# A change to a kernel

A Trainium2 kernel in raw Bass. Each change is traced through the code before it is run; then its result is given, and at the end why.

## The inputs

The reference program's inputs, by name, type and shape:

~~~text
x: float32 [6250, 256]
src: int32 [206250]
dst: int32 [206250]
edge_weight1: float32 [206250, 1]
L0_gnn_Wq: float32 [256, 256]
L0_gnn_bq: float32 [256]
L0_gnn_Wk: float32 [256, 256]
L0_gnn_bk: float32 [256]
L0_gnn_Wv: float32 [256, 256]
L0_gnn_bv: float32 [256]
L0_gnn_Wo: float32 [256, 256]
L0_gnn_bo: float32 [256]
L0_mix_w_qkv: float32 [1536, 256]
L0_mix_w_out: float32 [256, 512]
L0_mix_b_out: float32 [256]
L0_ffn_gate_w: float32 [256, 8]
L0_ffn_gate_b: float32 [8]
L0_ffn_w1: float32 [8, 256, 1024]
L0_ffn_b1: float32 [8, 1024]
L0_ffn_w2: float32 [8, 1024, 256]
L0_ffn_b2: float32 [8, 256]
~~~

## The kernel

This version passes the check below. Parts that the changes do not touch are left out, as marked.

~~~python
import concourse.bass as bass
from concourse import mybir
from contextlib import ExitStack
N = 6250
NT = 49
NP = NT * 128
E = 206250
NB = 1612
NBP = 1664
EP = NBP * 128
D = 256
H = 8
C = 977
CP = 1024
CE = 978
J = 8
RING = 6
ROW = 520
BLK = 64
MB = 72
TW = 5
HR = 258
XW = 514
BATCHES = ((0, 1), (1, 2), (2, 4), (4, 6), (6, 7))
AHEAD = 35
MIX = 16
AUX = 8
CH = 300
QI = 320
WIDE = 50 * QI + 4 * J * ROW
ROW_WAITS = (10, 10, 10, 8)
EPS = 1e-5
BIG = 1e30
class Sem:
    def __init__(self, handle):
        self.h = handle
        self.n = 0
    def inc(self, ins, k=1):
        ins.then_inc(self.h, k)
        self.n += k
        return (self, self.n)
class Waits:
    def __init__(self):
        self.seen = {}
    def __call__(self, eng, *tokens):
        for tok in tokens:
            if tok is None:
                continue
            s, v = tok
            key = (id(eng), id(s))
            if self.seen.get(key, 0) < v:
                eng.wait_ge(s.h, v)
                self.seen[key] = v
def gps_layer_kernel(nc, x, src, dst, wall, ball, wmix, wqm, wout, wo, bo, b_out, gate_w, gate_b, w1, b1, w2, b2, out):
    f32 = mybir.dt.float32
    bf16 = mybir.dt.bfloat16
    f32r = mybir.dt.float32r
    i32 = mybir.dt.int32
    i16 = mybir.dt.int16
    u16 = mybir.dt.uint16
    ALU = mybir.AluOpType
    ACT = mybir.ActivationFunctionType
    AX = mybir.AxisListType
    V, S, T, G, Y = nc.vector, nc.scalar, nc.tensor, nc.gpsimd, nc.sync
    ctx = ExitStack()
    with ctx:
        sems = {}
        def sem(name):
            sems[name] = Sem(ctx.enter_context(nc.semaphore(name)))
            return sems[name]
        A = ctx.enter_context(nc.sbuf_tensor("arena", [128, 53008 - WIDE], f32))
        with nc.sbuf_tensor("halves", [128, WIDE], f32r) as HL:
            pass
        R12 = ctx.enter_context(nc.sbuf_tensor("wide", [128, WIDE], f32))
        top = [0]
        def take(n):
            top[0] += n
            assert top[0] <= 53008 - WIDE, top[0]
            return A[:, top[0] - n:top[0]]
        def r3(ap, b):
            return ap.rearrange("p (a b) -> p a b", b=b)
        def dram(name, shape, dt=f32):
            return nc.dram_tensor(name, shape, dt, kind="Internal").ap()
        ps = [ctx.enter_context(nc.psum_tensor(f"ps{i}", [128, 512], f32)) for i in range(8)]
        kv_d = dram("kv_d", [NP, ROW])
        q_d = dram("q_d", [NP, QI])
        dst_d = dram("dst_d", [NBP, 128], i32)
        src_d = dram("src_d", [NBP, 128], i32)
        xn_d = dram("xn_d", [NP, D])
        base_d = dram("base_d", [NP, D])
        at_d = dram("at_d", [NP, D])
        hb_d = dram("hb_d", [H * CP, HR])
        sv, sa, sp, sg = sem("sv"), sem("sa"), sem("sp"), sem("sg")
        wait = Waits()
        def v(ins):
            return sv.inc(ins)
        def a(ins):
            return sa.inc(ins)
        def g(ins):
            return sg.inc(ins)
        def dma(eng, o, i, s, **kw):
            return s.inc(eng.dma_start(o, i, **kw), 16)
        def product(o, pairs, first=True, last=True):
            for i, (l, r) in enumerate(pairs):
                m = T.matmul(o, l, r, start=(first and i == 0), stop=(last and i == len(pairs) - 1))
            return m
        R0 = take(12544)
        R1 = R12[:, 0:50 * QI]
        R2 = R12[:, 50 * QI:WIDE]
        R3 = take(3848 + TW * (CH + 2) // 2)
        IDX = R12[:, WIDE - 3200:WIDE]
        xnT = R0.rearrange("p (t k n) -> p t k n", k=2, n=128)
        some = A[:, top[0]:top[0] + 264]
        finite = A[:, top[0]:top[0] + 512]
# ... lines 115 to 118 left out
        M = r3(M_flat, 256)
# ... lines 120 to 145 left out
        def temp(n):
            pre[0] += n
            assert pre[0] <= 2048
            return R3[:, pre[0] - n:pre[0]]
# ... lines 150 to 177 left out
        v(V.tensor_scalar(out=ident128, in0=ident, scalar1=128.0, scalar2=None, op0=ALU.mult))
# ... lines 179 to 181 left out
        v(V.tensor_scalar(out=valid, in0=e0, scalar1=float(N - 48 * 128), scalar2=None, op0=ALU.is_lt))
        v(V.tensor_scalar(out=e1, in0=e0, scalar1=1.0, scalar2=None, op0=ALU.is_equal))
        v(V.tensor_copy(pidx, e0))
        v(V.tensor_scalar(out=big49, in0=e0, scalar1=float(NT), scalar2=1000.0, op0=ALU.is_equal, op1=ALU.mult))
# ... lines 186 to 189 left out
        def load_x(grp, q=Y):
            b = grp % 3
            if grp < 6:
                r = x[grp * 896:(grp + 1) * 896, :].rearrange("(t p) d -> p t d", p=128)
                return dma(q, xbuf[b], r, s_x[b])
            r = x[grp * 896:grp * 896 + 768, :].rearrange("(t p) d -> p t d", p=128)
            dma(q, xbuf[b][:, 0:6, :], r, s_x[b])
            return dma(q, xbuf[b][0:N - 48 * 128, 6, :], x[48 * 128:N, :], s_x[b])
        t_x = {0: load_x(0, S)}
        s_w = sem("s_w")
        W = r3(R2[:, 0:1536], 768)
        bal = R2[:, 1536:2304]
        wmx = r3(R2[:, 2304:4352], 1024)
# ... lines 203 to 238 left out
        st = take(42)
        mv = take(14)
        rs, nmr = take(7), temp(7)
        def spread(xt, js):
            for i in js:
                last = v(V.bn_stats(st[:, 6 * i:6 * i + 6], xt[:, i, :]))
            wait(V, last)
            for i in js:
                v(V.bn_aggr(mv[:, 2 * i:2 * i + 2], st[:, 6 * i:6 * i + 6]))
        def inverse_root(o, i, eps=None):
            wait(S, a(S.activation(o, i, ACT.Ln, bias=epsc if eps is None else eps)))
            return a(S.activation(o, o, ACT.Exp, scale=-0.5))
        def root(n):
            wait(S, (sv, sv.n))
            return inverse_root(rs[:, 0:n], r3(mv, 2)[:, 0:n, 1])
        def center(xt, i, o=None):
            wait(V, (sv, sv.n))
            o = xt if o is None else o
            return v(V.tensor_scalar(out=o[:, i, :], in0=xt[:, i, :], scalar1=mv[:, 2 * i:2 * i + 1],
                                     scalar2=rs[:, i:i + 1], op0=ALU.subtract, op1=ALU.mult))
        def norm(xt, n, o=None):
            spread(xt, range(n))
            wait(V, root(n))
            for i in range(n):
                last = center(xt, i, o)
            return last
# ... lines 265 to 321 left out
        QUARTERS = [(0, 13), (13, 26), (26, 39), (39, 50)]
        more = [None]
        t_kv = []
        def pump(n=1):
            for _ in range(n):
                if more[0] is not None and next(more[0], "end") == "end":
                    more[0] = None
        s_rows = [sem(f"s_row{i}") for i in range(4)]
        t_rows = []
        def take_rows(t_blk):
            wait(G, t_blk, t_ed)
            for q, (c0, c1) in enumerate(QUARTERS):
                for c in range(c0, c1):
                    t = s_rows[q].inc(G.indirect_dma_start(out=rows[:, c, :], out_offset=None, in_=dst_d,
                                                           in_offset=bass.IndirectOffsetOnAxis(ap=blki[:, c:c + 1], axis=0)), 16)
                t_rows.append(t)
        def take_own(t_rp):
            wait(G, t_rp, t_src)
            for c in range(NT):
                t_own = s_ix.inc(G.indirect_dma_start(out=own[c // 32][:, c % 32, :], out_offset=None, in_=src_d,
                                                      in_offset=bass.IndirectOffsetOnAxis(ap=rpc[:, c:c + 1], axis=1)), 16)
            return t_own
        def keep_own(t_own):
            wait(Y, t_own)
            ids_of = q_d.rearrange("(p c) d -> p c d", c=NT)
            dma(Y, ids_of[:, 0:32, 256:QI], own[0].bitcast(f32), s_own)
            t_own_.append(dma(Y, ids_of[:, 32:NT, 256:QI], own[1].bitcast(f32), s_own))
        def ranks():
# ... lines 350 to 396 left out
            wait(V, t)
            v(V.tensor_tensor(part_f[:, 0:NT], start_[:, 0:NT], part_f[:, 0:NT], ALU.subtract))
            wait(T, t)
            t_base = sp.inc(T.matmul(ps[7][:, 0:1], tri, start_[:, NT - 1:NT], start=True, stop=True))
            yield
            yield
# ... lines 403 to 418 left out
            for q in range(14):
                if q < 13:
                    b = ps[5 + 2 * (q % 2)]
                    wait(T, read.get(q - 2))
                    for i in range(min(4, NT - 4 * q)):
                        c = 4 * q + i
                        T.matmul(b[:, i * 128:(i + 1) * 128], start_hi[:, c:c + 1].to_broadcast([128, 128]), ident128, start=True, stop=False)
                        T.matmul(b[:, i * 128:(i + 1) * 128], start_lo[:, c:c + 1].to_broadcast([128, 128]), identb, start=False, stop=False)
                        m = T.matmul(b[:, i * 128:(i + 1) * 128], trib, OHc[:, c, :], start=False, stop=True)
                    made[q] = sp.inc(m)
                if q >= 1:
                    u = q - 1
# ... lines 431 to 444 left out
            wait(V, t)
            for c0, c1 in QUARTERS:
                c1 = min(c1, NT)
                t = v(V.tensor_tensor(low[:, c0:c1, :], iota.unsqueeze(1).to_broadcast([128, c1 - c0, 128]),
                                      rest[:, c0:c1].unsqueeze(2).to_broadcast([128, c1 - c0, 128]), ALU.is_equal))
                yield
            found, sorted_ = {}, ps[7]
            def spread_values(q):
                c0, c1 = QUARTERS[q]
                c1 = min(c1, NT)
                n = c1 - c0
                wait(V, (sv, sv.n))
                t = v(V.tensor_tensor(high[:, 0:n, :], iota[:, 0:NT].unsqueeze(1).to_broadcast([128, n, NT]),
                                      part_f[:, c0:c1].unsqueeze(2).to_broadcast([128, n, NT]), ALU.is_equal))
                wait(V, t, found.get(q - 2))
                spread_to[q] = v(V.tensor_tensor(spreadv[q % 2][:, 0:n, :, :], high[:, 0:n, :].unsqueeze(2).to_broadcast([128, n, 3, NT]),
                                                 vals[:, c0:c1, :].unsqueeze(3).to_broadcast([128, n, 3, NT]), ALU.mult))
                yield
            def place(q):
                c0, c1 = QUARTERS[q]
                c1 = min(c1, NT)
                wait(T, spread_to[q])
                for c in range(c0, c1):
                    m = T.matmul(sorted_[:, 0:3 * NT], low[:, c, :], spreadv[q % 2][:, c - c0, :, :].rearrange("p c n -> p (c n)"),
                                 start=(c == 0), stop=(c == NT - 1))
                    if c - c0 == (c1 - c0) // 2:
                        sp.inc(m)
                        yield
                found[q] = sp.inc(m)
            keep_own(t_own)
            spread_to = {}
            for q in range(5):
                if q < 4:
                    yield from spread_values(q)
                if q > 0:
                    yield from place(q - 1)
                    yield
            yield
            yield
            yield from tables(found[3], r3(sorted_[:, 0:3 * NT], NT))
        qi = r3(R1, QI)
        qs = qi[:, :, 0:256]
        own = [r3(R2[:, 4352:6400], BLK).bitcast(i32), r3(R3[:, 2048:2048 + (NT - 32) * BLK], BLK).bitcast(i32)]
        s_ix, s_own, s_q, s_q0 = sem("s_ix"), sem("s_own"), sem("s_q"), sem("s_q0")
        t_own_ = []
        maskT = R3[:, 2048:2048 + (NT + 1) * MB // 2].bitcast(bf16).rearrange("p (t c j) -> p t c j", c=BLK // J, j=J + 1)
        rpc = temp(50).bitcast(i32)
        ind = temp(CH)
        nth = R3[:, 32:32 + CH]
        nrow, last_, few = R3[0:1, 2560:2560 + CH], R3[0:1, 2976:2976 + CH + 4], R3[0:1, 3400:3400 + NT]
        spot = R3[0:1, 2048:2048 + CH]
        tabC = R3[0:1, 3848:3848 + TW * (CH + 2) // 2].bitcast(i16).rearrange("p (c w) -> p c w", w=TW)
        tabF = R3[0:1, 3848:3848 + TW * (CH + 2) // 2].bitcast(u16)
        t_rg = [None]
        def tables(t_tb, digit):
            t = v(V.memset(degS, 0.0))
            v(V.memset(rpS, float(E)))
            fx, fy = sml[0][:, 0:NT], sml[2][:, 0:NT]
            wait(V, t_tb, t, (sv, sv.n))
            v(V.tensor_copy(fx, digit[:, 0, :]))
            v(V.tensor_copy(rpS[:, 0:NT], digit[:, 1, :]))
            v(V.tensor_copy(degS[:, 0:NT], digit[:, 2, :]))
            wait(V, (sv, sv.n))
            t_ds = v(V.tensor_copy(permS[:, 0:NT], fx))
            wait(V, t_h0, *t_own_)
            t_q49 = v(V.memset(qi[:, NT, :], 0.0))
            wait(G, t_q49, t_ds, *t_own_, *t_qs)
            for c in range(NT):
                (s_q0 if c < RING else s_q).inc(G.indirect_dma_start(out=qi[:, c, :], out_offset=None, in_=q_d,
                                                                     in_offset=bass.IndirectOffsetOnAxis(ap=permS[:, c:c + 1], axis=0)), 16)
            yield
            wait(T, t_ds)
            t = sp.inc(T.transpose(ps[5][0:50, 0:128], degS, ident))
            yield
            yield
            wait(V, t)
            mxd = sml[2]
            mtmp = sml[0]
            t = v(V.tensor_reduce(mxd[0:50, 0:1], ps[5][0:50, 0:128], AX.X, ALU.max))
            wait(V, t)
            t = v(V.tensor_scalar(out=mxd[0:50, 1:2], in0=mxd[0:50, 0:1], scalar1=float(J - 1), scalar2=float(J), op0=ALU.add, op1=ALU.max))
            wait(V, t)
            t = v(V.tensor_copy(mxd[0:50, 2:3].bitcast(i32), mxd[0:50, 1:2]))
# ... lines 528 to 536 left out
            T.matmul(ps[5][0:1, 128:178], mxd[0:50, 4:5], ident[0:50, 0:50], start=True, stop=True)
            t = sp.inc(T.matmul(ps[5][0:50, 192:193], tri[0:50, 0:50], mxd[0:50, 5:6], start=True, stop=True))
            t_i = v(V.tensor_copy(nth[:, 0:128], iota))
            for i in range(1, 3):
# ... lines 541 to 549 left out
            t = v(V.tensor_tensor(pe, pf, mxd[0:50, 5:6], ALU.add))
            v(V.scalar_tensor_tensor(out=cf[:, 0:1], in0=pf, scalar=-8.0, in1=mxd[0:50, 6:7], op0=ALU.mult, op1=ALU.subtract))
            v(V.tensor_scalar(out=cf[:, 2:3], in0=pidx[0:50, :], scalar1=-64.0, scalar2=None, op0=ALU.mult))
            v(V.tensor_scalar(out=cf[:, 1:2], in0=pidx[0:50, :], scalar1=-64.0, scalar2=None, op0=ALU.mult))
# ... lines 554 to 558 left out
            v(V.scalar_tensor_tensor(out=cf[:, 1:2], in0=pf, scalar=8.0, in1=cf[:, 1:2], op0=ALU.mult, op1=ALU.add))
            t = v(V.scalar_tensor_tensor(out=ind[0:50, :], in0=nth[0:50, :], scalar=pe, in1=ind[0:50, :], op0=ALU.is_ge, op1=ALU.subtract))
            wait(T, t)
            made_ = []
            for i in range(3):
                made_.append(sp.inc(T.matmul(ps[5 + i][0:1, 0:CH], cf[:, i:i + 1], ind[0:50, :], start=True, stop=True)))
            v(V.tensor_scalar(out=mtmp[0:1, 0:NT], in0=mtmp[0:1, 0:NT], scalar1=0.0, scalar2=None, op0=ALU.max))
            wait(V, (sv, sv.n))
            v(V.tensor_copy(nsl[0:1, 0:NT], mtmp[0:1, 0:NT]))
# ... lines 568 to 572 left out
            wait(T, t)
            made_.append(sp.inc(T.matmul(ps[5][0:1, 0:CH], cf[:, 3:4], ind[0:50, :], start=True, stop=True)))
            wait(V, t, made_[1])
            v(V.memset(last_[:, 0:4], 0.0))
            v(V.tensor_scalar(out=nrow, in0=nrow, scalar1=0.0, scalar2=8.0, op0=ALU.max, op1=ALU.min))
            t = v(V.scalar_tensor_tensor(out=spot, in0=nth[0:1, :], scalar=8.0, in1=ps[6][0:1, 0:CH], op0=ALU.mult, op1=ALU.add))
            wait(V, t)
# ... lines 580 to 604 left out
            t = v(V.tensor_scalar(out=mtmp[0:1, 50:51], in0=mtmp[0:1, 50:51], scalar1=float((MIX + 3 + AUX) * RING - RING - 1),
                                  scalar2=float(RING + 1), op0=ALU.max, op1=ALU.add))
            wait(V, t)
            t = v(V.tensor_scalar(out=mtmp[0:1, 51:52], in0=mtmp[0:1, 50:51], scalar1=65536 // RING + 1.0, scalar2=None, op0=ALU.mult))
            wait(V, t)
            t = v(V.tensor_copy(mtmp[0:1, 52:53].bitcast(i32), mtmp[0:1, 51:52]))
            wait(V, t)
            t_rg[0] = v(V.tensor_scalar(out=nsl[0:1, 62:63], in0=mtmp[0:1, 52:53].bitcast(i32), scalar1=16, scalar2=None, op0=ALU.arith_shift_right))
            yield
            wait(V, t_h0)
            v(V.memset(maskT[:, :, :, J], 0.0))
            t_nch = v(V.tensor_tensor(maskT[:, :, :, 0:J],
                                      r3(iota[:, 0:BLK], J).unsqueeze(1).to_broadcast([128, NT + 1, BLK // J, J]),
                                      degS.unsqueeze(2).unsqueeze(3).to_broadcast([128, NT + 1, BLK // J, J]), ALU.is_ge))
            wait(V, (sv, sv.n))
            t_nch = v(V.memset(maskT[:, :, 0, J], 1.0))
            wait(V, t_nch)
            v(V.tensor_scalar(out=maskT, in0=maskT, scalar1=-BIG, scalar2=None, op0=ALU.mult))
        wait(V, t_w)
        v(V.tensor_scalar(out=W[:, :, 512:768], in0=W[:, :, 512:768], scalar1=32.0 ** -0.5, scalar2=None, op0=ALU.mult))
        t_bl = v(V.tensor_scalar(out=bal[:, 512:768], in0=bal[:, 512:768], scalar1=32.0 ** -0.5, scalar2=None, op0=ALU.mult))
        t_W = t_bl
        wait(V, t_W)
        stage = [R2[:, 9984 + 776 * i:9984 + 776 * (i + 1)] for i in range(3)]
        stv = [st_[:, 256:520].rearrange("p (h e) -> p h e", e=33) for st_ in stage]
        for i in range(3):
            v(V.memset(stv[i][:, :, 32], 1.0))
        s_sq, s_st = [[sem(f"{n}{i}") for i in range(3)] for n in ("s_sq", "s_st")]
        t_qs, t_st = [None] * 3, [None] * 3
        t_q, t_mm, t_ev = {}, {}, {}
        t_xT = {}
        t_tp = {}
        W0 = r3(R0[:, 8320:10368], 1024)
        mean = R3[:, 0:32]
        def mix_mean():
            wait(V, t_w2)
            t = v(V.tensor_reduce(mean, wmx.rearrange("p k (g d) -> p (k g) d", d=64), AX.X, ALU.add))
            wait(V, t)
            return v(V.tensor_scalar(out=mean, in0=mean, scalar1=1.0 / 64, scalar2=None, op0=ALU.mult))
        def center_s(xt, i, t_nm):
            wait(S, t_nm)
            return a(S.activation(xt[:, i, :], xt[:, i, :], ACT.Identity, bias=nmr[:, i:i + 1], scale=rs[:, i:i + 1]))
        def query(u):
            b = ps[u % 4][:, 0:256]
            wait(T, t_xT[u], t_q.get(u - 4), t_W)
            tm = sp.inc(product(b, [(xnT[:, u, k, :], W[:, k, 512:768]) for k in range(2)]))
            wait(V, tm, t_qs[u % 3])
            t_q[u] = v(V.tensor_tensor(stage[u % 3][:, 520:776], b, bal[:, 512:768], ALU.add))
            wait(Y, t_q[u])
            t_qs[u % 3] = dma(Y, q_d[u * 128:(u + 1) * 128, 0:256], stage[u % 3][:, 520:776], s_sq[u % 3])
        def key_value(u):
            wait(T, t_q[max(z for z in range(NT) if z % 4 == u % 4)], t_ev.get(u - 4))
            t_mm[u] = sp.inc(product(ps[u % 4][:, :], [(xnT[:, u, k, :], W[:, k, 0:512]) for k in range(2)]))
        def key_value_out(u):
            b = ps[u % 4]
            wait(V, t_mm[u], t_st[u % 3])
            v(V.tensor_tensor(stage[u % 3][:, 0:256], b[:, 0:256], bal[:, 0:256], ALU.add))
            t_ev[u] = v(V.tensor_tensor(stv[u % 3][:, :, 0:32], r3(b[:, 256:512], 32), r3(bal[:, 256:512], 32), ALU.add))
            wait(Y, t_ev[u])
            t_st[u % 3] = dma(Y, kv_d[u * 128:(u + 1) * 128, :], stage[u % 3][:, 0:ROW], s_st[u % 3])
        s_xn = sem("s_xn")
        t_nm = {}
        s_hz = sem("s_hz")
        wait(Y, t_em)
        t_h0 = dma(Y, hb_d[0:512, :].rearrange("(p j) d -> p (j d)", p=128), blank, s_hz)
        more[0] = ranks()
        for grp in range(7):
            for j in range(7):
                t = grp * 7 + j
                if grp > 0 and j + 2 < 7:
                    t_n[grp, j + 2] = center_s(xbuf[grp % 3], j + 2, t_nm[grp])
                if grp + 1 < 7 and j in (2, 3, 4):
                    wait(V, t_x[grp + 1])
                    spread(xbuf[(grp + 1) % 3], range(0, 2) if j == 2 else range(2, 4) if j == 3 else range(4, 7))
                if grp + 1 < 7 and j == 5:
                    wait(S, t_n[grp, 6])
                    t_sq_ = root(7)
                if grp + 1 < 7 and j == 6:
                    wait(V, t_sq_)
                    t_nm[grp + 1] = v(V.scalar_tensor_tensor(out=nmr, in0=r3(mv, 2)[:, :, 0], scalar=-1.0, in1=rs, op0=ALU.mult, op1=ALU.mult))
                    for i in range(2):
                        t_n[grp + 1, i] = center_s(xbuf[(grp + 1) % 3], i, t_nm[grp + 1])
                pt = ps[(6, 4)[t % 2]]
                wait(T, t_n[grp, j] if grp else t_n[0, 6], t_xT.get(t - 2), t_id)
                for k in range(2):
                    t_tp[t] = sp.inc(T.transpose(pt[:, k * 128:(k + 1) * 128], xbuf[grp % 3][:, j, k * 128:(k + 1) * 128], ident))
                wait(S, t_tp[t])
                t_xT[t] = a(S.activation(xnT[:, t, :, :], r3(pt[:, 0:256], 128), ACT.Copy))
                if t > 0:
                    query(t - 1)
                pump()
            if grp + 3 < 7:
                if grp + 3 == 6:
                    wait(V, t_tp[grp * 7 + 6])
                    wait(Y, v(V.memset(xbuf[0][:, 6, :], 0.0)))
                wait(Y, t_tp[grp * 7 + 6])
                t_x[grp + 3] = load_x(grp + 3)
        query(NT - 1)
        for u in range(NT + 1):
            if u < NT:
                key_value(u)
            if u > 0:
                key_value_out(u - 1)
            if u % 3 == 1 and u // 3 < 7:
                grp = u // 3
                wait(Y, t_xT[grp * 7 + 6])
                dma(Y, xn_d[grp * 896:(grp + 1) * 896, :].rearrange("(t p) d -> p t d", p=128), r3(R0[:, grp * 1792:(grp + 1) * 1792], 256), s_xn)
            pump(2)
            if u == 43:
                t_wm = mix_mean()
                wait(V, (s_xn, s_xn.n), t_wm, t_mm[40])
                V.memset(st[:, 16:17], 64 * EPS)
                t_wm = v(V.tensor_tensor(W0.rearrange("p k (g d) -> p (k g) d", d=64), wmx.rearrange("p k (g d) -> p (k g) d", d=64),
                                         mean.unsqueeze(2).to_broadcast([128, 32, 64]), ALU.subtract))
        while more[0] is not None:
            pump()
        e_fr = sem("e_fr").h
        def grant(n, *tokens):
            wait(T, *tokens)
            for _ in range(n):
                T.nop().then_inc(e_fr, 1)
        grant(RING - 1, t_ev[NT - 1], *t_st, (s_xn, s_xn.n), t_wm)
        kvb = [b.rearrange("p (j n) -> p j n", n=ROW) for b in
               [z[:, i * J * ROW:(i + 1) * J * ROW] for z, i in ((R2, 0), (R0, 0), (R0, 1), (R2, 2), (R2, 3), (R2, 1))]]
        kvv = [b[:, :, 256:ROW].rearrange("p j (h e) -> p j h e", e=33) for b in kvb]
        prod = R3[:, 0:2048]
        slow, kvs, q_row, o_row = prod[:, 0:256], prod[:, 256:256 + ROW], prod[:, 776:776 + QI], prod[:, 1096:1352]
        sp_ = R0[:, 12416:12512]
        mo = [R0[:, 11392:11648], *means]
        aT = r3(R0[:, 11648:11904], 128)
        acc3 = acc.rearrange("p (h e) -> p h e", e=33)
        psE = [ps[0], ps[1], ps[5]]
        xm = [R0[:, 8320 + 512 * i:8576 + 512 * i] for i in range(RING)]
        xr = [R0[:, 8576 + 512 * i:8832 + 512 * i] for i in range(RING)]
        brow = R0[0:1, 11904:12416]
        xw_ = [r3(b, 128) for b in (R0[:, 10368:10624], R0[:, 10624:10880], R1[:, NT * QI:NT * QI + 256])]
        raw = R0[:, 10880:11392]
        wq_s, wou_s = r3(R0[:, 8320:9344], 256), r3(R0[:, 9344:10368], 256)
        T1 = R0[:, 10368:11392]
        dsb = R0[:, 11904:12416]
        kv_sb = [M_flat, dsb]
        k_ps, v_ps = ps[4][:, 0:256], ps[4][:, 256:512]
        ssq, rr_, eps64 = st[:, 0:8], st[:, 8:16], st[:, 16:17]
        xm3 = [r3(b, 128) for b in xm]
        S_ps = S_sb
        S3 = S_ps.rearrange("p (j h) -> p j h", h=8)
        p_ps = ps[3][:, 0:8 * J]
        p3 = p_ps.rearrange("p (j h) -> p j h", h=8)
        D3 = Db.rearrange("p (j h) -> p j h", h=8)
        q_ps = ps[2][:, 0:256]
        qsf = R1
        ixf = R1.bitcast(i32)
        mkf = R3[:, 2048:2048 + (NT + 1) * MB // 2].bitcast(bf16)
        base_ps = [ps[4][:, 0:256], ps[7][:, 0:256]]
        def esem(n):
            return sem("e_" + n).h
        e_arr = [esem(f"arr{i}") for i in range(RING)]
        e_d, e_e, e_pv, e_sc, e_al, e_dm = [esem(n) for n in ("d", "e", "pv", "sc", "al", "dm")]
        e_prod, e_red, e_mask, e_max, e_n0, e_n1, e_n2, e_n3 = [esem(n) for n in
            ("prod", "red", "mask", "max", "n0", "n1", "n2", "n3")]
        e_fin, e_tp, e_at, e_wo, e_ao = [esem(n) for n in ("fin", "tp", "at", "wo", "ao")]
        e_x, e_bs = [[esem(f"{n}{i}") for i in range(RING)] for n in ("x", "bs")]
# ... lines 767 to 774 left out
        XH = R12[:, 0:NT * XW].rearrange("p (t w) -> p t w", w=XW)
        s_x2 = [sem(f"s_x2_{i}") for i in range(7)]
        s_we = [sem("s_we0"), sem("s_we1")]
        w1r, w2r = r3(R0[:, 0:2048], 1024), r3(R0[:, 2048:4096], 256)
        t_x2 = {}
        def place(c):
            return (c + AHEAD) % NT
        def tiles_of(grp):
            return slice(place(7 * grp), place(7 * grp) + 7)
        def attention_in(grp):
            t_x2[grp] = dma(Y, XH[:, tiles_of(grp), 0:256], at_d[grp * 896:grp * 896 + 896, :].rearrange("(t p) d -> p t d", p=128), s_x2[grp])
        def base_in(grp):
            n_, r0, c0 = (7 if grp < 6 else 6), grp * 896 + 128, place(7 * grp)
            t_x2[grp] = dma(Y, XH[:, c0:c0 + n_, 256:512], base_d[r0:r0 + 128 * n_, :].rearrange("(t p) d -> p t d", p=128), s_x2[grp])
            if grp == 6:
                t_x2[grp] = dma(Y, XH[:, place(48), 256:512], base_d[0:128, :], s_x2[grp])
        loop = ExitStack()
        block = loop.enter_context(nc.Block())
        def regs(e, pre, names, init):
            out_ = []
            for n, i in zip(names, init):
                r = e.alloc_register(pre + n)
                e.reg_mov(r, i)
                out_.append(r)
            return out_
        def val(e, r, hi=1 << 24):
            return e.snap(r, min_val=0, max_val=hi)
        UNITS = 2 * NT
        def aligned(e, kind, end, hint=False):
            return nc.Fori(0, end, engines=(kind,))
        def rounds(e, pre, body, step, between, aux=AUX, kind=None):
            def turns(end, hint=False):
                return aligned(e, kind, end, hint) if kind is not None else e.Fori(0, end)
# ... lines 808 to 823 left out
        def late_tiles(e, ns, tl, tile):
            e.reg_mov(tl, 0)
            e.reg_load(ns, nsl[0:1, 0:1])
            with e.While(lambda: val(e, ns) > 0):
                e.reg_add(ns, ns, BLK)
                tile()
                e.reg_add(tl, tl, 1)
                e.reg_load(ns, nsl[0:1, bass.ds(val(e, tl, NT), 1)])
        def late_rows(e, ns, row_):
            with e.While(lambda: val(e, ns) > 0):
                row_()
                e.reg_add(ns, ns, -1)
        @block.sync
        def _(e):
            p, u, bs, last = regs(e, "y_", ["p", "u", "bs", "last"], [0, 0, 0, 0])
            def tile_in(k):
                e.dma_start(xm[k], xn_d[bass.ds(val(e, u, 47 * 128), 128), :]).then_inc(e_x[k], 16)
                e.dma_start(xr[k], x[bass.ds(val(e, u, 47 * 128), 128), :]).then_inc(e_x[k], 16)
                e.reg_add(u, u, 128)
# ... lines 843 to 849 left out
            for k in range(RING):
                e.nop().then_inc(e_ix, 1)
            e.wait_ge(sv.h, t_wm[1])
            e.wait_ge(s_xn.h, s_xn.n)
            used, w, hz = regs(e, "y_", ["used", "w", "hz"], [2, 0, 512])
            e.wait_ge(s_hz.h, 16)
            def mix_in(i):
                e.dma_start(xw_[i], xn_d[bass.ds(val(e, w, 47 * 128), 128), :].rearrange("p (k n) -> p k n", n=128)).then_inc(e_xw[i], 16)
                e.reg_add(w, w, 128)
            for i in range(3):
# ... lines 860 to 867 left out
            e.wait_ge(e_kv, UNITS - 6)
            e.dma_start(xw_[0], xn_d[48 * 128:NP, :].rearrange("p (k n) -> p k n", n=128)).then_inc(e_xw[0], 16)
            e.wait_ge(e_kv, UNITS)
            e.dma_start(wq_s, kpart(wqm)).then_inc(e_wm, 16)
            e.dma_start(wou_s, kpart(wout)).then_inc(e_wm, 16)
            e.wait_ge(e_kv, UNITS + 3)
            e.dma_start(xm[RING - 1], xn_d[48 * 128:NP, :]).then_inc(e_xs, 16)
            e.dma_start(xr[RING - 1][0:N - 48 * 128, :], x[48 * 128:N, :]).then_inc(e_xs, 16)
            e.dma_start(xr[RING - 1][N - 48 * 128:128, :], x[0:NP - N, :]).then_inc(e_xs, 16)
# ... lines 877 to 913 left out
                def fetch(j):
                    e.indirect_dma_start(out=kvb[k][:, j, :], out_offset=None, in_=kv_d,
                                         in_offset=bass.IndirectOffsetOnAxis(ap=ixb[k][:, j:j + 1], axis=0)).then_inc(e_arr[k], 16)
# ... lines 917 to 923 left out
            def late_row():
                e.reg_add(so, so, 1)
                e.reg_add(w2, w2, 16)
                e.wait_ge(e_so, so)
                e.nop().then_inc(e_dm, 1)
                e.indirect_dma_start(out=ixs, out_offset=None, in_=src_d, in_offset=bass.IndirectOffsetOnAxis(ap=offi, axis=1)
                                     ).then_inc(e_si, 16)
                e.wait_ge(e_si, w2)
                e.nop().then_inc(e_dm, 1)
                e.indirect_dma_start(out=kvs, out_offset=None, in_=kv_d, in_offset=bass.IndirectOffsetOnAxis(ap=ixs, axis=0)
                                     ).then_inc(e_sa, 16)
# ... lines 935 to 959 left out
        def _(e):
# ... lines 961 to 966 left out
            e.wait_ge(e_go, 1)
            e.wait_ge(sv.h, t_wm[1])
            e.wait_ge(s_q.h, s_q.n)
            e.wait_ge(s_q0.h, s_q0.n)
            e.activation(q_ps, qsf[:, 0:256], ACT.Copy).then_inc(e_q, 1)
            e.wait_ge(e_n0, 1)
            def tile_end():
                with e.If_eq(f_, 1):
                    e.reg_add(tp, tp, 1)
                    e.wait_ge(e_tp, tp)
                    e.activation(aT, r3(ps[6][:, 0:256], 128), ACT.Copy).then_inc(e_at, 1)
                    e.wait_ge(e_wo, tp)
                    e.activation(qsf[:, bass.ds(val(e, o_at, NT * QI), 256)], ps[6][:, 256:512], ACT.Copy).then_inc(e_ao, 1)
                    e.reg_add(o_at, o_at, QI)
            def base_out(k):
                e.reg_add(bc, bc, 1)
                e.reg_add(bd, bd, 1)
                e.wait_ge(e_bp, bc)
                e.activation(xm[k], base_ps[k % 2], ACT.Copy).then_inc(e_bc, 1)
                e.wait_ge(e_bc, bd)
                e.dma_start(base_d[bass.ds(val(e, u, 48 * 128), 128), :], xm[k]).then_inc(e_bs[k], 16)
                e.reg_add(u, u, 128)
            def take_raw():
                e.wait_ge(e_ks, g_)
                e.wait_ge(e_kv, g_)
                e.activation(raw, ps[4][:, :], ACT.Copy).then_inc(e_ke, 1)
# ... lines 993 to 1025 left out
            def record():
                e.reg_add(g_, g_, 1)
                e.reg_add(gn, gn, 1)
                e.load([f_, qa, ix_], tabF[:, bass.ds(val(e, g_, CH - 14) * TW + 2, 3)])
            def query():
                return e.activation(q_ps, qsf[:, bass.ds(val(e, qa, NT * QI), 256)], ACT.Copy)
            def indices(k):
                e.activation(ixb[k], ixf[:, bass.ds(val(e, ix_, NT * QI + 320 - J), J)], ACT.Copy).then_inc(e_ix, 1)
# ... lines 1034 to 1053 left out
            def first_out():
                for k in range(RING):
                    body(k, aux=k > 0)
            def last_out():
                base_out(RING - 2)
                base_out(RING - 1)
# ... lines 1060 to 1063 left out
            def late_row():
                e.reg_add(sd, sd, 1)
                e.wait_ge(e_sd, sd)
                e.activation(sp_[:, 32:48], sp_[:, 16:32], ACT.Exp).then_inc(e_se, 1)
            def late_tile():
                e.reg_add(ld, ld, 1)
                late_rows(e, ns, late_row)
                e.wait_ge(l_tp, ld)
                e.activation(aT, r3(ps[6][:, 0:256], 128), ACT.Copy).then_inc(l_at, 1)
                e.wait_ge(l_wo, ld)
                e.activation(o_row, ps[6][:, 256:512], ACT.Copy).then_inc(l_ao, 1)
# ... lines 1075 to 1083 left out
            def base_of(k):
                o = base_ps[k % 2]
                e.matmul(o, ident, xr[k], start=True, stop=False)
                for i in range(2):
                    e.matmul(o, xm3[k][:, i, :], M[:, i, :], start=False, stop=False)
                e.matmul(o, ones[0:1, :], brow[:, 0:256], start=False, stop=False)
                e.matmul(o, ones[0:1, :], brow[:, 256:512], start=False, stop=True).then_inc(e_bp, 1)
            def keys_values(slot, half):
                for o, c in ((k_ps, 256 * half), (v_ps, 512 + 256 * half)):
                    for i in range(2):
                        m = e.matmul(o, xw_[slot][:, i, :], W0[:, i, c:c + 256], start=(i == 0), stop=(i == 1))
                m.then_inc(e_kv, 1)
            def dots(half, last=False):
                for i in range(2):
                    c = 256 * half + 128 * i
                    m = e.matmul(ps[7][:, c:c + 128], kv_sb[half][:, 128 * i:128 * i + 128], kv_sb[half][:, 256 + 128 * i:384 + 128 * i],
                                 start=False, stop=(last and i == 1))
                return m
# ... lines 1102 to 1105 left out
            def mix_step(i):
                e.wait_ge(e_ks, cg)
                dots((i + 1) % 2)
                t = (i + 1) // 2
                if i % 2 == 1:
                    e.wait_ge(e_xw[t % 3], mw)
                e.wait_ge(e_ke, cg)
                keys_values(t % 3, (i + 1) % 2)
# ... lines 1114 to 1136 left out
            def first_base():
                e.wait_ge(e_ke, UNITS + 3)
                e.wait_ge(e_br, 32)
                e.wait_ge(e_xs, 48)
                base_of(RING - 1)
            def turn(k):
                e.reg_add(tp, tp, 1)
                e.wait_ge(e_fin, tp)
                e.nop().then_inc(e_dm, 1)
                e.wait_ge(e_ao, tp)
                e.transpose(ps[6][:, 0:128], mo[k % 3][:, 0:128], ident)
                e.transpose(ps[6][:, 128:256], mo[k % 3][:, 128:256], ident).then_inc(e_tp, 1)
            def project():
                e.wait_ge(e_at, tp)
                e.matmul(ps[6][:, 256:512], aT[:, 0, :], wo_s[:, 0, :], start=True, stop=False)
                e.matmul(ps[6][:, 256:512], aT[:, 1, :], wo_s[:, 1, :], start=False, stop=True).then_inc(e_wo, 1)
            def record():
                e.reg_add(cg, cg, 1)
                e.load([f_], tabF[:, bass.ds(val(e, cg, CH - 14) * TW + 2, 1)])
# ... lines 1156 to 1186 left out
            def late_tile():
                e.reg_add(ld, ld, 1)
                e.wait_ge(e_ao, NT + 1)
                e.nop().then_inc(e_dm, 1)
                e.wait_ge(l_fin, ld)
                e.transpose(ps[6][:, 0:128], mo[0][:, 0:128], ident)
                e.transpose(ps[6][:, 128:256], mo[0][:, 128:256], ident).then_inc(l_tp, 1)
                e.wait_ge(l_at, ld)
                e.matmul(ps[6][:, 256:512], aT[:, 0, :], wo_s[:, 0, :], start=True, stop=False)
                e.matmul(ps[6][:, 256:512], aT[:, 1, :], wo_s[:, 1, :], start=False, stop=True).then_inc(l_wo, 1)
            late_tiles(e, ns, tl, late_tile)
        @block.vector
        def _(e):
# ... lines 1200 to 1218 left out
            def link(ins):
                e.reg_add(sl, sl, 1)
                ins.then_inc(e_sl, 1)
                e.wait_ge(e_sl, sl)
            def divide(out_, done):
                e.tensor_scalar(out=rin, in0=acc3[:, :, 32], scalar1=1e-30, scalar2=None, op0=ALU.max).then_inc(e_n2, 1)
                e.wait_ge(e_n2, tf)
                e.reciprocal(rin, rin).then_inc(e_n3, 1)
                e.wait_ge(e_n3, tf)
                e.tensor_tensor(out_.rearrange("p (h d) -> p h d", d=32), acc3[:, :, 0:32],
                                rin.unsqueeze(2).to_broadcast([128, 8, 32]), ALU.mult).then_inc(done, 1)
            def scores(k, count, arrived):
                e.wait_ge(e_arr[k], arrived)
                e.tensor_tensor(prod.rearrange("p (j n) -> p j n", n=256), kvb[k][:, :, 0:256],
                                q_ps.unsqueeze(1).to_broadcast([128, J, 256]), ALU.mult).then_inc(e_prod, 1)
                e.wait_ge(e_prod, count)
                e.tensor_reduce(S_ps[:, 0:8 * J], prod.rearrange("p (n d) -> p n d", d=32), AX.X, ALU.add).then_inc(e_red, 1)
            scores(0, 1, 16 * J)
            def record(k):
                e.reg_add(cg, cg, 1)
                e.reg_add(c6, c6, 1)
                e.load([arr, p, f_], tabF[:, bass.ds(val(e, cg, CH - 14) * TW, 3)])
            def total(k):
                e.wait_ge(e_fr, c6)
                e.tensor_tensor(acc, acc, psE[(k + 1) % 3][:, 0:264], ALU.add).then_inc(e_sc, 1)
            def tile_end(k):
                with e.If_eq(f_, 1):
                    e.reg_add(tf, tf, 1)
                    e.wait_ge(e_sc, cg)
                    divide(mo[k % 3], e_fin)
            def fade(k):
                e.wait_ge(e_sc, cg)
                e.tensor_tensor(acc3, acc3, alpha[(k + 3) % RING].unsqueeze(2).to_broadcast([128, 8, 33]), ALU.mult).then_inc(e_al, 1)
            def body(k):
                b = (k - 1) % RING
# ... lines 1254 to 1258 left out
                e.wait_ge(e_e, cg)
                e.tensor_tensor(kvv[b], kvv[b], p3.unsqueeze(3).to_broadcast([128, J, 8, 33]), ALU.mult).then_inc(e_pv, 1)
                e.wait_ge(e_red, cg)
                e.tensor_tensor(S3[:, 0:J + 1, :], S3[:, 0:J + 1, :], m_now.unsqueeze(2).to_broadcast([128, J + 1, 8]), ALU.add
                                ).then_inc(e_mask, 1)
                e.wait_ge(e_mask, cg)
                e.tensor_reduce(peak, S_ps.rearrange("p (j h) -> p h j", h=8), AX.X, ALU.max).then_inc(e_max, 1)
                e.wait_ge(e_max, cg)
                e.tensor_tensor(D3, S3[:, 0:J + 1, :], peak.unsqueeze(1).to_broadcast([128, J + 1, 8]), ALU.subtract).then_inc(e_d, 1)
                e.wait_ge(e_d, cg)
                e.tensor_copy(S3[:, J, :], peak)
# ... lines 1270 to 1338 left out
        for grp in range(2, 7):
# ... lines 1340 to 1353 left out
        v(V.tensor_scalar(out=rev, in0=iota[:, 0:8], scalar1=-1.0, scalar2=8.0, op0=ALU.mult, op1=ALU.add))
# ... lines 1355 to 1359 left out
        v(V.tensor_scalar(out=void, in0=valid, scalar1=-16384.0, scalar2=16384.0, op0=ALU.mult, op1=ALU.add))
# ... lines 1361 to 1366 left out
        def seq(ins):
            wait(V, v(ins))
        gate_ps = [ps[7], ps[2]]
        def turn_h(u):
            pt = ps[4 + u % 3]
            wait(T, t_h[u], t_hT.get(u - 3))
            for k in range(2):
                m = T.transpose(pt[:, k * 128:(k + 1) * 128], XH[:, place(u), 256 + k * 128:256 + (k + 1) * 128], ident)
            t_ = sp.inc(m)
            wait(S, t_, t_lg.get(u - 3))
            t_hT[u] = a(S.activation(hT[u % 3], r3(pt[:, 0:256], 128), ACT.Copy))
        def gate(u):
            wait(T, t_hT[u], t_ld.get(u // 7 - 2))
            for k in range(2):
                m = T.matmul(gate_ps[u // 7 % 2][:, u % 7 * 8:u % 7 * 8 + 8], hT[u % 3][:, k, :], gw[:, k, :], start=(k == 0), stop=(k == 1))
            t_lg[u] = sp.inc(m)
        def logits(grp):
            wait(V, t_lg[grp * 7 + 6])
            t_ld[grp] = v(V.tensor_tensor(e3(L)[:, grp * 7:grp * 7 + 7, :], e3(gate_ps[grp % 2][:, 0:56]),
                                          gbias.unsqueeze(1).to_broadcast([128, 7, 8]), ALU.add))
# ... lines 1387 to 1438 left out
        def advance():
            if routes and next(routes[0], "end") == "end":
                routes.pop(0)
# ... lines 1442 to 1445 left out
        def spread2(grp):
            s2, mv2 = st2[grp % 2], mvs[grp % 2]
            wait(V, t_x2[grp], t_h.get(grp * 7 - 8))
            part = XH[:, tiles_of(grp), :]
            t_sum[grp] = v(V.tensor_tensor(part[:, :, 0:256], part[:, :, 0:256], part[:, :, 256:512], ALU.add))
            wait(V, t_sum[grp])
            for i in range(7):
                last = v(V.bn_stats(s2[:, 6 * i:6 * i + 6], part[:, i, 0:256]))
            wait(V, last)
            for i in range(7):
                v(V.bn_aggr(mv2[:, 2 * i:2 * i + 2], s2[:, 6 * i:6 * i + 6]))
            return (sv, sv.n)
        def root2(grp, t_):
            wait(S, t_)
            return inverse_root(rss[grp % 2], r3(mvs[grp % 2], 2)[:, :, 1])
        def scale2(grp, t_):
            r = rss[grp % 2]
            wait(V, t_)
            return v(V.scalar_tensor_tensor(out=nms[grp % 2], in0=r3(mvs[grp % 2], 2)[:, :, 0], scalar=-1.0, in1=r, op0=ALU.mult, op1=ALU.mult))
        def out_group(grp):
            wait(Y, t_sum[grp])
            if grp < 6:
                return dma(Y, out[grp * 896:(grp + 1) * 896, :].rearrange("(t p) d -> p t d", p=128), XH[:, tiles_of(grp), 0:256], s_o)
            dma(Y, out[grp * 896:grp * 896 + 768, :].rearrange("(t p) d -> p t d", p=128), XH[:, place(42):place(48), 0:256], s_o)
            return dma(Y, out[48 * 128:N, :], XH[0:N - 48 * 128, place(48), 0:256], s_o)
        def center_h(u):
            i, b = u % 7, u // 7 % 2
            t_h[u] = a(S.activation(XH[:, place(u), 256:512], XH[:, place(u), 0:256], ACT.Identity, bias=nms[b][:, i:i + 1], scale=rss[b][:, i:i + 1]))
# ... lines 1474 to 1488 left out
        def load_w(e, i):
            wait(Y, t_ws[i].get(e - 1))
            t_wl[i][e] = dma(Y, (w1r, w2r)[i], kpart((w1, w2)[i][e]), s_we[i])
        def split(eng, inc, hi, lo, x):
            wait(eng, inc(eng.tensor_copy(hi, x)))
            return inc(eng.tensor_tensor(lo, x, hi.bitcast(f32), ALU.subtract))
        def split_w(e, i):
            w, hi, lo = [z[:, o:o + 2048] for z, o in ((R0, 2048 * i), (HL, (25344, 20480)[i]), (HL, (27392, 22528)[i]))]
            wait(G, t_wl[i][e], (t_l1, t_l2)[i].get(e - 1))
            for c in range(0, 2048, 256):
                t = g(G.tensor_copy(hi[:, c:c + 256], w[:, c:c + 256]))
            wait(G, t)
            for c in range(0, 2048, 256):
                t_ws[i][e] = g(G.tensor_tensor(lo[:, c:c + 256], w[:, c:c + 256], hi[:, c:c + 256].bitcast(f32), ALU.subtract))
# ... lines 1503 to 1539 left out
        def load_r(e):
            wait(Y, t_sc, t_o, t_xp.get(e - 2), *t_y.get(e - 2, ()))
            r = hb_d[e * CP:(e + 1) * CP, :].rearrange("(j p) d -> p j d", p=128)
            first = dma(Y, rowb[e % 2][0], r[:, 0:4, :], s_rf[e % 2])
            return first, dma(Y, rowb[e % 2][1], r[:, 4:8, :], s_re[e % 2])
# ... lines 1545 to 1548 left out
        def turn(e, jj):
            wait(T, t_rl[e][jj])
            for k in range(2):
                b = ps[k]
                wait(T, bank_free.get(k))
                for j in range(4):
                    m = T.transpose(b[:, j * 128:(j + 1) * 128], rowb[e % 2][jj][:, j, k * 128:(k + 1) * 128], ident)
                t_xp[e] = sp.inc(m)
                wait(V, t_xp[e], t_l1.get(e - 1))
                bank_free[k] = split(V, v, *[z[:, k, jj * 512:(jj + 1) * 512] for z in (xh, xl)], b[:, :])
            t_xc[e] = bank_free[1]
        COLS = [(0, 490), (490, 488)]
# ... lines 1561 to 1571 left out
        for e in range(8):
# ... lines 1573 to 1579 left out
            for f in range(8):
                for n, (c0, cw) in enumerate(COLS):
                    i = 2 + (f * 2 + n) % 4
                    wait(T, bank_free.get(i))
                    fs, cs = slice(f * 128, (f + 1) * 128), slice(c0, c0 + cw)
                    t = sp.inc(product(ps[i][:, 0:cw], [(l[:, k, fs], r[:, k, cs]) for k in range(2)
                                                        for l, r in ((w1h, xh), (w1h, xl), (w1l, xh))]))
                    wait(S, t, t_l2.get(e - 1), t_hs.get(e * 8 + f - 2))
                    for o in (hf[f % 2][:, cs], hh[:, f, cs]):
                        bank_free[i] = a(S.activation(o, ps[i][:, 0:cw], ACT.Relu, bias=b1_s[:, e * 8 + f:e * 8 + f + 1]))
# ... lines 1590 to 1596 left out
            for j in range(0, 8, 2):
# ... lines 1598 to 1600 left out
                q = e * 4 + j // 2
                wait(T, bank_free.get(i))
                for jj in (j, j + 1):
                    js = slice(jj * 128, (jj + 1) * 128)
# ... lines 1605 to 1611 left out
                y = yv[q % 4]
                wait(V, t_l2[e], t_yq.get(q - 4))
                bank_free[i] = v(V.tensor_tensor(r3(y, 256), r3(ps[i][:, :], 256),
                                                 b2_s[:, e * 256:(e + 1) * 256].unsqueeze(1).to_broadcast([128, 2, 256]), ALU.add))
# ... lines 1616 to 1635 left out
def kernel(x, src, dst, edge_weight1, L0_gnn_Wq, L0_gnn_bq, L0_gnn_Wk, L0_gnn_bk, L0_gnn_Wv, L0_gnn_bv, L0_gnn_Wo,
# ... lines 1637 to 1654 left out
    for name, arr in arrays.items():
        arr = np.ascontiguousarray(arr)
        feed["in_" + name] = arr
        args.append(nc.dram_tensor("in_" + name, arr.shape, mybir.dt.from_np(arr.dtype), kind="ExternalInput").ap())
    out = nc.dram_tensor("out_0", (N, D), mybir.dt.float32, kind="ExternalOutput").ap()
# ... lines 1660 to 1663 left out
~~~

## The check

Each version is built for the chip and then run in the instruction-level simulator with its race detector on. The run must end, and the outputs must be finite and agree with the reference within bounds. A version can fail by a data race, a semaphore race, a deadlock, NaN or inf, wrong values, a read of memory that it has not written, or a refusal by the build. The simulator fills memory that was never written with NaN and refuses most reads of bytes that still belong to an earlier tile.

## Change 1, to the kernel above

~~~diff
--- before.py
+++ after.py
@@ -28,7 +28,7 @@
 CH = 300
 QI = 320
 WIDE = 50 * QI + 4 * J * ROW
-ROW_WAITS = (10, 10, 10, 8)
+ROW_WAITS = (14, 12, 12, 10)
 EPS = 1e-5
 BIG = 1e30
 class Sem:
@@ -645,18 +645,18 @@
             wait(S, t_nm)
             return a(S.activation(xt[:, i, :], xt[:, i, :], ACT.Identity, bias=nmr[:, i:i + 1], scale=rs[:, i:i + 1]))
         def query(u):
-            b = ps[u % 4][:, 0:256]
-            wait(T, t_xT[u], t_q.get(u - 4), t_W)
+            b = ps[2 + u % 2][:, 0:256]
+            wait(T, t_xT[u], t_q.get(u - 2), t_W)
             tm = sp.inc(product(b, [(xnT[:, u, k, :], W[:, k, 512:768]) for k in range(2)]))
             wait(V, tm, t_qs[u % 3])
             t_q[u] = v(V.tensor_tensor(stage[u % 3][:, 520:776], b, bal[:, 512:768], ALU.add))
             wait(Y, t_q[u])
             t_qs[u % 3] = dma(Y, q_d[u * 128:(u + 1) * 128, 0:256], stage[u % 3][:, 520:776], s_sq[u % 3])
         def key_value(u):
-            wait(T, t_q[max(z for z in range(NT) if z % 4 == u % 4)], t_ev.get(u - 4))
-            t_mm[u] = sp.inc(product(ps[u % 4][:, :], [(xnT[:, u, k, :], W[:, k, 0:512]) for k in range(2)]))
+            wait(T, t_ev.get(u - 2))
+            t_mm[u] = sp.inc(product(ps[u % 2][:, :], [(xnT[:, u, k, :], W[:, k, 0:512]) for k in range(2)]))
         def key_value_out(u):
-            b = ps[u % 4]
+            b = ps[u % 2]
             wait(V, t_mm[u], t_st[u % 3])
             v(V.tensor_tensor(stage[u % 3][:, 0:256], b[:, 0:256], bal[:, 0:256], ALU.add))
             t_ev[u] = v(V.tensor_tensor(stv[u % 3][:, :, 0:32], r3(b[:, 256:512], 32), r3(bal[:, 256:512], 32), ALU.add))
@@ -692,30 +692,25 @@
                 t_xT[t] = a(S.activation(xnT[:, t, :, :], r3(pt[:, 0:256], 128), ACT.Copy))
                 if t > 0:
                     query(t - 1)
-                pump()
+                    key_value(t - 1)
+                    key_value_out(t - 1)
+                pump(3)
             if grp + 3 < 7:
                 if grp + 3 == 6:
                     wait(V, t_tp[grp * 7 + 6])
                     wait(Y, v(V.memset(xbuf[0][:, 6, :], 0.0)))
                 wait(Y, t_tp[grp * 7 + 6])
                 t_x[grp + 3] = load_x(grp + 3)
+            wait(Y, t_xT[grp * 7 + 6])
+            dma(Y, xn_d[grp * 896:(grp + 1) * 896, :].rearrange("(t p) d -> p t d", p=128), r3(R0[:, grp * 1792:(grp + 1) * 1792], 256), s_xn)
         query(NT - 1)
-        for u in range(NT + 1):
-            if u < NT:
-                key_value(u)
-            if u > 0:
-                key_value_out(u - 1)
-            if u % 3 == 1 and u // 3 < 7:
-                grp = u // 3
-                wait(Y, t_xT[grp * 7 + 6])
-                dma(Y, xn_d[grp * 896:(grp + 1) * 896, :].rearrange("(t p) d -> p t d", p=128), r3(R0[:, grp * 1792:(grp + 1) * 1792], 256), s_xn)
-            pump(2)
-            if u == 43:
-                t_wm = mix_mean()
-                wait(V, (s_xn, s_xn.n), t_wm, t_mm[40])
-                V.memset(st[:, 16:17], 64 * EPS)
-                t_wm = v(V.tensor_tensor(W0.rearrange("p k (g d) -> p (k g) d", d=64), wmx.rearrange("p k (g d) -> p (k g) d", d=64),
-                                         mean.unsqueeze(2).to_broadcast([128, 32, 64]), ALU.subtract))
+        key_value(NT - 1)
+        key_value_out(NT - 1)
+        t_wm = mix_mean()
+        wait(V, (s_xn, s_xn.n), t_wm, t_mm[40])
+        V.memset(st[:, 16:17], 64 * EPS)
+        t_wm = v(V.tensor_tensor(W0.rearrange("p k (g d) -> p (k g) d", d=64), wmx.rearrange("p k (g d) -> p (k g) d", d=64),
+                                 mean.unsqueeze(2).to_broadcast([128, 32, 64]), ALU.subtract))
         while more[0] is not None:
             pump()
         e_fr = sem("e_fr").h
~~~

### Trace

1. Hunks in order.
- `ROW_WAITS` goes from 38 in total to 48. It is a count used inside `ranks`.
- `query` moves from banks `ps[0..3]` to `ps[2..3]`, with reuse wait `t_q.get(u - 2)`.
- `key_value` and `key_value_out` move to `ps[0..1]`, with reuse wait `t_ev.get(u - 2)`.
- The tile loop now issues key/value work for `t - 1` and calls `pump(3)` instead of `pump()`.
- The `xn_d` stores move to the end of each group.
- The second loop, with its `pump(2)` calls, is gone. The `W0` preparation comes after all tiles.

2. Query banks. For u=0, `ps[2]` has no earlier token. For u=2, T waits `t_q[0]`, the vector read of `ps[2]`. For u=24 it waits `t_q[22]`. For u=48, on `ps[2]`, it waits `t_q[46]`. Each bank is reused only after its reader completed. `t_xT[u]` orders the `xnT` read, and this closes.

3. Key/value banks. For u=0, `ps[0]` is no longer shared with any query. `key_value(0)` follows `query(0)` on T, which already waited `t_xT[0]` and `t_W`, so `xnT` and `W` are ready. For u=2, T waits `t_ev[0]`. That token is the second vector read of the bank. The first read precedes it in VectorE's strict FIFO and both increment `sv`, so the count at `t_ev[0]` covers both. For u=48 it waits `t_ev[46]`. This closes.

4. Staging buffers. Query writes columns 520:776 of `stage[u % 3]` after `t_qs[u % 3]`. Key/value writes 0:520 after `t_st[u % 3]`. These columns are disjoint and each store has its own semaphore. At u=3 the waits name the stores of u=0. Closed.

5. `xn_d` stores. After group 0, Y waits `t_xT[6]` and reads `R0[:, 0:1792]`, tiles 0 to 6. ScalarE is FIFO, so the count of tile 6 covers tiles 0 to 5. The last group reads `R0[:, 10752:12544]` after `t_xT[48]`. Closed.

6. `W0` is `R0[:, 8320:10368]`, covering parts of tiles 32 to 40. Its write waits for all `s_xn`, for the mean, and for `t_mm[40]`. On T, `query(40)` precedes `key_value(40)`, so every matmul reading those tiles is complete. The `st` column written beside it is last used by earlier vector statistics. Closed.

7. Generator pace, the remaining effect of `pump(3)`. In the old code, 49 pumps happened in the tile loop, and only then came `query(48)` and the two-per-tile pumps. Anything in `ranks` past its 49th yield was therefore issued after every query. The new tile loop makes 49 * 3 = 147 pumps. At t=0 three are made with no query issued. At t=24 the count is 75 with queries 0 to 23 issued. At t=48 it is 147 with queries 0 to 47 issued.

8. Question: does anything near the end of `ranks` rely on all queries being issued? In `tables`: `wait(G, t_q49, t_ds, *t_own_, *t_qs)`, then 49 gathers `in_=q_d` with offsets from `permS`. `t_qs` is expanded when the line is traced, so it holds the newest three stores known at that time. If it is reached after tile t, it covers stores only up to query t-1. The permutation spans all node rows, so every tile of `q_d` is needed. No later line makes the query stores wait for the gathers, or the gathers for later stores.

9. How many yields precede that line? The visible ones are two after `t_base`, four for `low`, four in `spread_values`, four inside `place`, four after `place`, and two before `tables`; with about one per trip of the 14-trip bank loop: about 34. The row waits give 48 if each unit is one yield. That is about 82. Parts of `ranks` are left out, so the exact total cannot be formed. The old version needed the gather only after pump 49, which about 72 satisfies. The new one needs at least 147 yields, which would take about 65 hidden ones. Ten extra row waits against 98 extra early pumps do not supply this.

10. With about 100 yields, `tables` starts at pump 101, tile t=33. Then `t_qs` covers queries 0 to 32. Queries 33 to 48 still write `q_d[u * 128:(u + 1) * 128, 0:256]` on the sync queue while the Pool gathers read arbitrary rows. The Trainium skill's DMA page says that DMAs are not ordered by queue or engine and that only the completion semaphore orders them. No such wait exists for those stores. With 120 yields the start is t=40 and queries 40 to 48 remain unordered.

11. A second place with the same cause. `tables` writes `ps[5 + i][0:1, 0:CH]` for i = 0..2, which includes `ps[6]`. The tile loop uses `ps[(6, 4)[t % 2]]` for transposes, read by ScalarE at `t_xT[t]`. In the old order those reads were over. Issued inside the tile loop, the `ps[6]` matmul follows `wait(T, t)`, a vector token. The most recent even tile's ScalarE copy need not be complete, since T waits `t_xT.get(t - 2)` only at a later transpose. The next transpose into `ps[6]` likewise has no wait on the vector read of `ps[6][0:1, 0:CH]`. The Trainium skill's PSUM page makes a TensorE write beside another engine's access to the same bank and quadrant a collision. This needs `tables` to be several yields further on, still inside 147 under the same count.

12. Semaphores and progress. `s_sq`, `s_st` and `s_xn` keep their full 16 increments per transfer, and nothing awaited is removed. `grant` still follows the drain of `more`. No cycle appears.

13. Weighing. The bank split, staging, `xn_d` and `W0` changes hold. The early gather of `q_d` against later query stores is the first fault expected, with the `ps[6]` overlap behind it. Unwritten rows read as NaN would be a consequence of the same missing order. The forecast is a data race on `q_d` or a PSUM bank. The uncertainty is the hidden yield count in `ranks`.

Verdict before the run: it fails with a data race (chance of passing: 16 in 100).

### Result

The version produced NaN or inf.

~~~text
NonfiniteError: q_d has 10496 nan elements, 25.624999999999996% of the runs that the gather moves
~~~

## Trying a fix

Steps 8 to 10 name this fault. The 10496 NaN elements in `q_d` are 41 rows of 256 query columns; 25.625% of 128 rows times `QI` = 320. `tables` must start its gathers only once query 48 has put its store in `t_qs`; this also settles step 11.

~~~diff
--- before.py
+++ after.py
@@ -498,4 +498,6 @@
         t_rg = [None]
         def tables(t_tb, digit):
+            while NT - 1 not in t_q:
+                yield
             t = v(V.memset(degS, 0.0))
             v(V.memset(rpS, float(E)))
@@ -707,4 +709,6 @@
         key_value(NT - 1)
         key_value_out(NT - 1)
+        while more[0] is not None:
+            pump()
         t_wm = mix_mean()
         wait(V, (s_xn, s_xn.n), t_wm, t_mm[40])
@@ -712,6 +716,4 @@
         t_wm = v(V.tensor_tensor(W0.rearrange("p k (g d) -> p (k g) d", d=64), wmx.rearrange("p k (g d) -> p (k g) d", d=64),
                                  mean.unsqueeze(2).to_broadcast([128, 32, 64]), ALU.subtract))
-        while more[0] is not None:
-            pump()
         e_fr = sem("e_fr").h
         def grant(n, *tokens):
~~~

`tables` now idles until `query(NT - 1)` is traced, so `t_qs` covers every store and the transposes through `ps[6]` are over. Draining before `mix_mean` keeps `t_wm` later than the table writes for blocks that wait on it. The idle yields end, since the drain follows query 48. The risk is in unprinted parts of `ranks`, which still run earlier and may share a buffer with the tile loop. A pass is more likely than not. Chance of passing: 72 in 100.

The patched version passed the check.

The pass confirms that the gathers came too early; the patched version was not run on a chip. The guard in `tables` cures the fault. It gives up running any of `tables` beside the tile loop, whose tripled pumps otherwise stay. The second drain position also puts the `W0` preparation after all of `ranks`. That the guard keeps step 11's `ps[6]` accesses apart follows from the code.

## Why change 1 failed

The rule comes from the check: `q_d` counts as NaN until it is stored, and a wait on `*t_qs` covers only the tokens in the list when the line is traced. Before the change, `pump()` reached the gathers only after `query(NT - 1)`, when the three tokens held the final counts of their semaphores and so covered every query store.

A chip would be harmed too, gathering stale DRAM, since only a completion wait orders the DMAs, as the Trainium skill's DMA page states.

The trace in hindsight. Steps 8 to 10 reached the cause, and the t = 33 example agrees with the message. Step 13 went wrong only in ranking a race first; its sentence that NaN would be "a consequence of the same missing order" holds. The ranking assumed that the race report would precede the value check, without following the first gather. By step 10's own case, queries 33 to 48 had not been issued in program order, and their stores lay many instructions after the gather's last wait. The gather would likely meet NaN rows before any conflicting store.

Step 11 overstates one side. `query(t - 1)` waits `t_xT[t - 1]`, so when `t` is odd the newest `ps[6]` copy is already awaited; only an even `t` leaves it open. The printed lines still show no wait on the vector read before the later transpose into `ps[6]`; this was not run alone. The patched version lacks this fault, because `tables` goes on only after `query(NT - 1)`, whose T wait names `t_xT[48]`.

To carry over. When a generator is pumped faster beside a producer loop, check every wait that expands a mutable token list at issue time, and count which producers exist then. If the missing ones write DRAM for the first time, the check may report NaN rather than a race.
